# A change to a kernel

A Trainium2 kernel in raw Bass. Each change is traced through the code before it is run; then its result is given, and at the end why.

## The inputs

The reference program's inputs, by name, type and shape:

~~~text
x: float32 [2048, 64]
adj: int32 [2048, 2048]
L0_gnn_W: float32 [64, 64]
L0_gnn_a: float32 [128, 1]
L1_gnn_w_k: float32 [64, 8]
L1_gnn_w_q: float32 [64, 8]
L2_gnn_W: float32 [64, 64]
L2_gnn_a: float32 [128, 1]
L3_gnn_W: float32 [64, 64]
L3_gnn_a: float32 [128, 1]
~~~

## The kernel

This version passes the check below. Parts that the changes do not touch are left out, as marked.

~~~python
from contextlib import ExitStack
import concourse.bass as bass
from concourse import mybir
ALU = mybir.AluOpType
# ... lines 5 to 10 stand in the diff
    PART = 128
    F = 64
    N = x_in.shape[1] // F * PART
    NT = N // PART
    GT = 4
    NG = NT // GT
    GW = GT * PART
    FV = F + 1
    E = 8
    NL = 3
    LW = 2 * F + 2
    STACK = 9 * E
# ... lines 23 to 31 stand in the diff
        def sem(name):
            return ctx.enter_context(nc.semaphore(name))
        adj = sb("adj", [PART, NG, NT, GW], U8)
        prob = sb("prob", [PART, NG, NT, GW], F32)
        x = sb("x", [PART, NT, F], F32)
        y = sb("y", [PART, NT, F], F32)
        val = sb("val", [PART, 2, NT, FV], F32)
        wts = sb("wts", [F, NL * LW + 2 * E], F32)
        a_rep = [prob[0:F, 0, al, 0:PART + 2] for al in range(NL)]
        w_src = sb("w_src", [F, NL, PART], F32)
        w_ext = sb("w_ext", [F, NL, F + 2], F32)
# ... lines 43 to 67 stand in the diff
        q_stack = y[:, :, :].bitcast(BF16)[:, :, 0:STACKM]
        mx = sb("mx", [PART, 3, NT], F32)
# ... lines 70 to 76 stand in the diff
            return slice(g * GT, (g + 1) * GT)
        SLOT = [0, 1, 0]
        x_loaded = sem("x_loaded")
        w_loaded = sem("w_loaded")
        adj_loaded = [sem(f"adj_loaded{n}") for n in range(NG * 4)]
        stored = sem("stored")
        zeroed = sem("zeroed")
        ident_ready = sem("ident_ready")
        consts_ready = sem("consts_ready")
        arep_ready = sem("arep_ready")
        wa_done = sem("wa_done")
# ... lines 88 to 94 stand in the diff
        dmax_one = sem("dmax_one")
        dmax_spread = sem("dmax_spread")
        dmax_ready = sem("dmax_ready")
        shift_ready = sem("shift_ready")
        tr_done = sem("tr_done")
        xT_ready = sem("xT_ready")
        wh_done = sem("wh_done")
        src_done = sem("src_done")
        d_ready = sem("d_ready")
        relu_ready = sem("relu_ready")
        r_ready = sem("r_ready")
        b_ready = sem("b_ready")
# ... lines 107 to 112 stand in the diff
        neg_ready = sem("neg_ready")
        e_ready = sem("e_ready")
        y0_ready = sem("y0_ready")
        y_ready = sem("y_ready")
# ... lines 117 to 125 stand in the diff
        kq_step = sem("kq_step")
# ... lines 127 to 142 stand in the diff
            if layer == 0:
                return 2 * g
            if layer == "h":
                return 2 * g + 1
            return 2 * NG + (layer - 1) * NG + g
        def turn_at(al, g):
            return {0: 0, "h": 1, 1: 2, 2: 3}[al] * NG + g
        LAYER = [0, 2, 3]
        TERM = [1.0, 0.5, 0.0, 1.0 / 6.0]
        block = ctx.enter_context(nc.Block())
        @block.sync
        def _(sp):
            sp.dma_start(x[:, :, :], x_in.rearrange("p (t f) -> p t f", f=F)).then_inc(x_loaded, 16)
            sp.dma_start(wts[:, :], weights_in).then_inc(w_loaded, 16)
            for g in range(NG):
                sp.wait_ge(x_ready, 3 * NG + g + 1)
                sp.dma_start(out[:, g * GT * F:(g + 1) * GT * F],
                             x[:, tiles(g), :].rearrange("p t f -> p (t f)")).then_inc(stored, 16)
            sp.wait_ge(stored, 16 * NG)
        def norm_pool(pool, i, is_h):
            b = i % 2
            pool.wait_ge(mv_ready, i + 1)
            if is_h:
# ... lines 166 to 179 stand in the diff
            for g in range(NG):
                for c in range(4):
                    pool.dma_start(adj[:, g, 4 * c:4 * c + 4, :],
                                   adj_in[g, :, 4 * c * GW:(4 * c + 4) * GW].rearrange("p (t i) -> p t i", i=GW),
                                   max_dma_last_dim=8192).then_inc(adj_loaded[4 * g + c], 16)
                    if g == 0 and c == 0:
# ... lines 186 to 191 stand in the diff
            for layer in range(1, 4):
                for g in range(NG):
# ... lines 194 to 200 stand in the diff
            act.wait_ge(d_ready, k + 1)
            act.activation(b_col[:, al % 2, tiles(g)], d_col[:, tiles(g)], ACT.Exp, bias=shift[:, al, 2:3],
                           scale=1.0 - slopes[al]).then_inc(b_ready, 1)
            act.activation(val[:, SLOT[al], tiles(g), F], d_col[:, tiles(g)], ACT.Exp, bias=shift[:, al, 3:4],
                           scale=slopes[al]).then_inc(weight_ready, 1)
        def row_act(act, al, g):
            k = al * NG + g
            act.wait_ge(src_done, k + 1)
            act.activation(r_row[:, g, :], psum[:, SRC, :], ACT.Relu, bias=shift[:, al, 1:2],
                           scale=1.0 - slopes[al]).then_inc(relu_ready, 1)
            act.wait_ge(relu_ready, k + 1)
            act.activation(r_row[:, g, :], r_row[:, g, :], ACT.Exp, scale=-1.0).then_inc(r_ready, 1)
        def elu_act(act, al, g):
            k = al * NG + g
            act.wait_ge(h_ready, k + 1)
# ... lines 216 to 232 stand in the diff
                    act.wait_ge(stackT_done, 2 * g + which + 1)
                    act.activation(dst[0:STACKM, g, :], turned_stack(which), ACT.Copy).then_inc(stackT_ready, 1)
            for g in range(NG):
                act.wait_ge(mT_done, g + 1)
# ... lines 237 to 247 stand in the diff
        def _(act):
# ... lines 249 to 269 stand in the diff
                    layer1_act(act)
# ... lines 271 to 280 stand in the diff
                    dve.wait_ge(adj_loaded[4 * g + jt // 4], 16)
            dve.scalar_tensor_tensor(out=prob[:, g, jt, :], in0=r_row[:, g, :], scalar=b_col[:, al % 2, jt:jt + 1],
                                     in1=adj[:, g, jt, :], op0=ALU.max, op1=ALU.mult).then_inc(p_ready, 1)
        def elu_dve(dve, al, g, step):
            k = al * NG + g
            b = k % 2
            a = acc(g)
            if step == 0:
                dve.wait_ge(acc_done, k + 1)
                dve.reciprocal(rinv[:, tiles(g)], a[:, :, F]).then_inc(rinv_ready, 1)
            if step == 1:
                dve.wait_ge(rinv_ready, k + 1)
                dve.tensor_tensor(h[:, b], a[:, :, 0:F], rinv[:, tiles(g)].unsqueeze(2).to_broadcast([PART, GT, F]),
                                  ALU.mult).then_inc(h_ready, 1)
            if step == 2:
                dve.wait_ge(h_ready, k + 1)
                dve.scalar_tensor_tensor(out=y[:, tiles(g), :], in0=h[:, b], scalar=0.0, in1=x[:, tiles(g), :],
                                         op0=ALU.max, op1=ALU.add).then_inc(y0_ready, 1)
            if step == 3:
                dve.wait_ge(e_ready, k + 1)
                dve.wait_ge(y0_ready, k + 1)
                dve.scalar_tensor_tensor(out=y[:, tiles(g), :], in0=e[:, b], scalar=-1.0, in1=y[:, tiles(g), :],
                                         op0=ALU.add, op1=ALU.add).then_inc(y_ready, 1)
        def norm_dve(dve, i, g, step, src, dst, given, count, done):
            b = i % 2
            if step == 0:
                dve.wait_ge(given, count)
                for q in range(GT):
                    last = dve.bn_stats(stats[:, b, q, :], src[:, g * GT + q, 0:F])
                last.then_inc(stats_ready, 1)
            if step == 1:
                dve.wait_ge(stats_ready, i + 1)
                for q in range(GT):
                    last = dve.bn_aggr(mv[:, b, q, :], stats[:, b, q, :])
# ... lines 315 to 323 stand in the diff
            norm_dve(dve, norm_at(layer, g), g, step, y, x, y_ready, layer * NG + g + 1, x_ready)
        def d_dve(dve, al, g):
            dve.wait_ge(wh_done, al * NG + g + 1)
            dve.tensor_copy(d_col[:, tiles(g)], wh(g if al == 0 else WH)[:, :, F + 1]).then_inc(d_ready, 1)
        def values_dve(dve, al, g):
            dve.wait_ge(weight_ready, al * NG + g + 1)
# ... lines 330 to 335 stand in the diff
            n = 6 * g
            dve.tensor_copy(kq[:, 0], src).then_inc(kq_step, 1)
            for a in range(3):
                n += 1
                dve.wait_ge(kq_step, n)
                dve.tensor_copy(kq_part[:, a], kq[:, a]).then_inc(kq_step, 1)
                if a < 2:
                    n += 1
                    dve.wait_ge(kq_step, n)
                    dve.tensor_tensor(kq[:, a + 1], kq[:, a], kq_part[:, a], ALU.subtract).then_inc(kq_step, 1)
            dve.wait_ge(kq_step, n + 1)
            ks = k_stack[:, tiles(g), 0:STACK].rearrange("p t (a c e) -> p t a c e", a=3, c=3)
            qs = q_stack[:, tiles(g), 0:STACK].rearrange("p t (a c e) -> p t a c e", a=3, c=3)
            for a in range(3):
                dve.tensor_copy(ks[:, :, a, :, :], kq_part[:, a, :, 0:E].unsqueeze(2).to_broadcast([PART, GT, 3, E]))
                last = dve.tensor_copy(qs[:, :, :, a, :],
                                       kq_part[:, a, :, E:2 * E].unsqueeze(2).to_broadcast([PART, GT, 3, E]))
# ... lines 353 to 394 stand in the diff
                dve.tensor_copy(k_stack[:, :, STACK + a], mx[:, a, :]).then_inc(m_step, 1)
                if a < 2:
# ... lines 397 to 410 stand in the diff
                    product_dve(dve, n, g)
                    if n == 3:
                        for step in range(3):
                            layer_norm_dve(dve, 1, g, step)
                        d_dve(dve, 1, g)
                        values_dve(dve, 1, g)
        @block.vector
# ... lines 418 to 427 stand in the diff
                o = al * LW + 2 * F
                dve.tensor_copy(w_ext[:, al, 0:F], wts[:, al * LW:al * LW + F])
                dve.tensor_copy(a_rep[al][:, 0:PART], wts[:, o:o + 1].to_broadcast([F, PART]))
                last = dve.tensor_copy(a_rep[al][:, PART:PART + 2], wts[:, o:o + 2])
            last.then_inc(arep_ready, 1)
            dve.wait_ge(wa_done, 1)
            for al in range(NL):
                wa = psum[0:F, 5 + al, 0:PART + 2]
                dve.tensor_copy(w_src[:, al, :], wa[:, 0:PART])
                last = dve.tensor_copy(w_ext[:, al, F:F + 2], wa[:, PART:PART + 2])
            last.then_inc(wcopy_ready, 1)
# ... lines 439 to 445 stand in the diff
            dve.tensor_reduce(dmax[:, :], d_col[:, :], AX_X, ALU.max).then_inc(dmax_part, 1)
            dve.wait_ge(dmax_turned, 1)
            dve.tensor_reduce(dmax1[:, :], psum[0:1, MISC, 0:PART], AX_X, ALU.max).then_inc(dmax_one, 1)
            dve.wait_ge(dmax_spread, 1)
            dve.tensor_copy(shift[:, 0, 0:1], psum[:, MISC, 384:385]).then_inc(dmax_ready, 1)
            dve.wait_ge(dmax_ready, 1)
            for al in range(NL):
                if al == 1:
                    dve.wait_ge(bound_ready, 1)
                c = shift[:, al, 0:1]
                dve.tensor_scalar(shift[:, al, 1:2], c, 1.0 - slopes[al], None, ALU.mult).then_inc(shift_ready, 1)
                dve.tensor_scalar(shift[:, al, 2:3], c, slopes[al] - 1.0, None, ALU.mult).then_inc(shift_ready, 1)
                dve.tensor_scalar(shift[:, al, 3:4], c, -slopes[al], None, ALU.mult).then_inc(shift_ready, 1)
            for g in range(NG):
                values_dve(dve, 0, g)
            for al in range(NL):
                for g in range(NG):
                    for jt in range(NT):
# ... lines 464 to 468 left out
                if al != 1:
                    for jt in range(NT):
# ... lines 471 to 473 left out
        def turn_pe(pe, n, src, g, given, count):
            pe.wait_ge(given, count)
            if n > 0:
                pe.wait_ge(xT_ready, n)
            for q in range(GT):
                last = pe.transpose(psum[0:F, TR, q * PART:(q + 1) * PART], src[:, g * GT + q, 0:F], ident[:, :])
            last.then_inc(tr_done, 1)
        def wh_pe(pe, al, g):
            k = al * NG + g
            pe.wait_ge(xT_ready, turn_at(al, g) + 1)
# ... lines 484 to 505 stand in the diff
            if al == 1:
# ... lines 507 to 533 stand in the diff
            return last
        def layer1_pe(pe):
            for g in range(NG):
                pe.wait_ge(stacks_ready, g + 1)
                if g == 0:
                    pe.wait_ge(relu_ready, NG)
                for which, stack in ((0, k_stack), (1, q_stack)):
                    if g > 0:
# ... lines 542 to 600 stand in the diff
            src_pe(pe, al, g)
        @block.tensor
        def _(pe):
            pe.wait_ge(arep_ready, 1)
            pe.wait_ge(w_loaded, 16)
            for al in range(NL):
                last = pe.matmul(psum[0:F, 5 + al, 0:PART + 2], wts[:, al * LW + F:al * LW + 2 * F], a_rep[al],
                                 start=True, stop=True)
            last.then_inc(wa_done, 1)
            pe.wait_ge(ident_ready, 1)
            pe.wait_ge(x_loaded, 16)
            pe.wait_ge(wcopy_ready, 1)
            for g in range(NG):
                turn_pe(pe, turn_at(0, g), x, g, x_loaded, 16)
                wh_pe(pe, 0, g)
            pe.wait_ge(wsq_ready, 1)
# ... lines 617 to 623 stand in the diff
            for g in range(NG):
                src_pe(pe, 0, g)
            for al in range(NL):
                for g in range(NG):
                    group_sums_pe(pe, al, g)
                if al == 0:
                    group_pe(pe, 0, NG - 1)
                    layer1_pe(pe)
def kernel(x, adj, L0_gnn_W, L0_gnn_a, L1_gnn_w_k, L1_gnn_w_q, L2_gnn_W, L2_gnn_a, L3_gnn_W, L3_gnn_a):
    import numpy as np
    import concourse.bacc as bacc
# ... lines 635 to 637 left out
    part, group = 128, 512
    x_rows = np.ascontiguousarray(np.asarray(x).reshape(n // part, part, f).transpose(1, 0, 2)).reshape(part, -1)
    adj_t = np.ascontiguousarray(np.asarray(adj).T.reshape(n // part, part, n // group, group).transpose(2, 1, 0, 3))
    adj_t = adj_t.reshape(n // group, part, -1)
    columns = []
    for w, a in ((L0_gnn_W, L0_gnn_a), (L2_gnn_W, L2_gnn_a), (L3_gnn_W, L3_gnn_a)):
# ... lines 644 to 650 stand in the diff
    out = nc.dram_tensor("out_rows", x_rows.shape, _mybir.dt.float32, kind="ExternalOutput").ap()
    graph_layers(nc, *args, out, slopes=(0.2, 0.2, 0.01))
    got = run_bass_kernel_spmd(nc, [arrays], core_ids=[0]).results[0]["out_rows"]
    return np.ascontiguousarray(np.asarray(got).reshape(part, n // part, f).transpose(1, 0, 2)).reshape(n, f)
~~~

## The check

Each version is built for the chip and then run in the instruction-level simulator with its race detector on. The run must end, and the outputs must be finite and agree with the reference within bounds. A version can fail by a data race, a semaphore race, a deadlock, NaN or inf, wrong values, a read of memory that it has not written, or a refusal by the build. The simulator fills memory that was never written with NaN and refuses most reads of bytes that still belong to an earlier tile.

## Change 1, to the kernel above

~~~diff
--- before.py
+++ after.py
@@ -5,6 +5,8 @@
 ACT = mybir.ActivationFunctionType
 F32 = mybir.dt.float32
 BF16 = mybir.dt.bfloat16
+F16 = mybir.dt.float16
+F8 = mybir.dt.float8e4
 U8 = mybir.dt.uint8
 AX_X = mybir.AxisListType.X
 def graph_layers(nc, x_in, adj_in, weights_in, out, slopes):
@@ -23,9 +25,12 @@
     STACKM = STACK + 3
     SCORE_SCALE = 1.0 / float(E) ** 0.5
     LN_EPS = 1e-5
-    NORM_SCALE = 2.0 ** 40
-    LN_BOUND = 2.0801
-    HALF_LN_SCALE = 0.5 * 40 * 0.6931471805599453
+    LENGTH_BOUND = float(F) ** 0.5 * 1.001
+    HALF = F * 2
+    VP = 2 * FV
+    PART_SCALE = 2.0 ** 12
+    LN_PART_SCALE = 12 * 0.6931471805599453
+    HIDE = 2.0 ** 40
     with ExitStack() as ctx:
         def sb(name, shape, dt):
             return ctx.enter_context(nc.sbuf_tensor(name, shape, dt))
@@ -43,25 +48,32 @@
         w_dst2 = sb("w_dst2", [F, NL], F32)
         ident = sb("ident", [PART, PART], F32)
         identb = sb("identb", [PART, PART], BF16)
+        hide = sb("hide", [PART, PART], BF16)
         ones = sb("ones", [F, PART], F32)
-        cst = sb("cst", [PART, 4], F32)
-        xT = sb("xT", [F, NG, GW], F32)
+        cst = sb("cst", [PART, 2], F32)
+        powers = sb("powers", [PART, 2, GT], F32)
+        xT = sb("xT", [PART, NG, GW], F32)
+        sumsT = sb("sumsT", [FV, 2, GW], F32)
         r_row = sb("r_row", [PART, NG, GW], F32)
         stackT = r_row[:, :, :].rearrange("p g i -> p (g i)").bitcast(BF16).rearrange("p (w g i) -> p w g i", w=2, g=NG)
         kT, qT = stackT[0:STACKM, 0], stackT[0:STACKM, 1]
+        prob16 = prob[:, :, :, :].bitcast(F16).rearrange("p g t (a i) -> p g t a i", a=2)
+        val16 = val[:, :, :, :].bitcast(F16)
+        hidden = adj[:, :, :, :].bitcast(F8)
+        row_max = xT
         d_col = sb("d_col", [PART, NT], F32)
         b_col = sb("b_col", [PART, 2, NT], F32)
         dmax = sb("dmax", [PART, 1], F32)
         dmax1 = sb("dmax1", [1, 1], F32)
         shift = sb("shift", [PART, NL, 4], F32)
-        ln_norm = sb("ln_norm", [PART, NL], F32)
+        w_norm = sb("w_norm", [PART, NL], F32)
+        w_norm2 = sb("w_norm2", [PART, NL], F32)
         rinv = sb("rinv", [PART, NT], F32)
         h = sb("h", [PART, 2, GT, F], F32)
         e = sb("e", [PART, 2, GT, F], F32)
         stats = sb("stats", [PART, 2, GT, 6], F32)
         mv = sb("mv", [PART, 2, GT, 2], F32)
-        v, lnv, r0, sq, vsq, corr, rstd = (sb(n, [PART, 2, GT], F32) for n in
-                                           ("v", "lnv", "r0", "sq", "vsq", "corr", "rstd"))
+        v, rstd = (sb(n, [PART, 2, GT], F32) for n in ("v", "rstd"))
         kq = sb("kq", [PART, 3, GT, 2 * E], F32)
         kq_part = sb("kq_part", [PART, 3, GT, 2 * E], BF16)
         k_stack = sb("k_stack", [PART, NT, STACKM], BF16)
@@ -70,7 +82,11 @@
         psum = ctx.enter_context(nc.psum_tensor("psum", [PART, 8, 512], F32))
         TR, SRC, WH, MISC = 4, 5, 6, 7
         def acc(b):
-            return psum[:, b, 0:GT * FV].rearrange("p (t f) -> p t f", f=FV)
+            return psum[:, 2 + b % 2, 0:GT * FV].rearrange("p (t f) -> p t f", f=FV)
+        def first_sums(q):
+            return psum[:, q // 2, (q % 2) * VP:(q % 2) * VP + HALF + 1]
+        def product_sums(k, q):
+            return psum[:, k % 2, q * HALF:(q + 1) * HALF]
         def wh(b):
             return psum[:, b, 0:GT * (F + 2)].rearrange("p (t f) -> p t f", f=F + 2)
         def tiles(g):
@@ -88,7 +104,7 @@
         wcopy_ready = sem("wcopy_ready")
         wsq_ready = sem("wsq_ready")
         wnorm_done = sem("wnorm_done")
-        lnnorm_ready = sem("lnnorm_ready")
+        wnorm_ready = sem("wnorm_ready")
         bound_ready = sem("bound_ready")
         dmax_part = sem("dmax_part")
         dmax_turned = sem("dmax_turned")
@@ -107,6 +123,8 @@
         weight_ready = sem("weight_ready")
         val_ready = sem("val_ready")
         p_ready = sem("p_ready")
+        sums_done = sem("sums_done")
+        sumsT_ready = sem("sumsT_ready")
         acc_done = sem("acc_done")
         rinv_ready = sem("rinv_ready")
         h_ready = sem("h_ready")
@@ -117,9 +135,7 @@
         stats_ready = sem("stats_ready")
         mv_ready = sem("mv_ready")
         v_ready = sem("v_ready")
-        lnv_ready = sem("lnv_ready")
-        r0_ready = sem("r0_ready")
-        newton = sem("newton")
+        rstd_ready = sem("rstd_ready")
         x_ready = sem("x_ready")
         hn_ready = sem("hn_ready")
         kq_done = sem("kq_done")
@@ -127,16 +143,25 @@
         stacks_ready = sem("stacks_ready")
         stackT_done = sem("stackT_done")
         stackT_ready = sem("stackT_ready")
+        parts_step = sem("parts_step")
+        hidden_ready = sem("hidden_ready")
+        adj_back = sem("adj_back")
         max_scores = sem("max_scores")
+        rowmax_ready = sem("rowmax_ready")
+        rowmax_turned = sem("rowmax_turned")
         mx_ready = sem("mx_ready")
         m_step = sem("m_step")
         mT_done = sem("mT_done")
         mT_ready = sem("mT_ready")
         scores_done = sem("scores_done")
         exp_done = sem("exp_done")
+        part_act = sem("part_act")
+        part_dve = sem("part_dve")
         pa_ready = sem("pa_ready")
         va_done = sem("va_done")
-        va_rinv = sem("va_rinv")
+        va_read = sem("va_read")
+        rows_ready = sem("rows_ready")
+        va_part = sem("va_part")
         va_ready = sem("va_ready")
         res_ready = sem("res_ready")
         def norm_at(layer, g):
@@ -166,14 +191,8 @@
                 pool.tensor_scalar(v[:, b, :], mv[:, b, :, 1], float(F), 1e-24, ALU.mult, ALU.max).then_inc(v_ready, 1)
             else:
                 pool.tensor_scalar(v[:, b, :], mv[:, b, :, 1], LN_EPS, None, ALU.add).then_inc(v_ready, 1)
-            pool.wait_ge(r0_ready, i + 1)
-            pool.tensor_tensor(sq[:, b, :], r0[:, b, :], r0[:, b, :], ALU.mult).then_inc(newton, 1)
-            pool.wait_ge(newton, 4 * i + 1)
-            pool.tensor_tensor(vsq[:, b, :], sq[:, b, :], v[:, b, :], ALU.mult).then_inc(newton, 1)
-            pool.wait_ge(newton, 4 * i + 2)
-            pool.tensor_scalar(corr[:, b, :], vsq[:, b, :], -0.5, 1.5, ALU.mult, ALU.add).then_inc(newton, 1)
-            pool.wait_ge(newton, 4 * i + 3)
-            pool.tensor_tensor(rstd[:, b, :], corr[:, b, :], r0[:, b, :], ALU.mult).then_inc(newton, 1)
+            pool.wait_ge(v_ready, i + 1)
+            pool.tensor_tensor(rstd[:, b, :], v[:, b, :], powers[:, 0, :], ALU.pow).then_inc(rstd_ready, 1)
         @block.gpsimd
         def _(pool):
             pool.memset(ident[:, :], 0.0).then_inc(zeroed, 1)
@@ -186,6 +205,10 @@
                         pool.wait_ge(zeroed, 1)
                         pool.affine_select(out=ident[:, :], in_=ident[:, :], compare_op=ALU.not_equal, fill=1.0,
                                            base=0, pattern=[[-1, PART]], channel_multiplier=1).then_inc(ident_ready, 1)
+            pool.wait_ge(wnorm_ready, 1)
+            pool.tensor_tensor(w_norm2[:, 1:NL], w_norm[:, 1:NL], powers[:, 1, 0:NL - 1], ALU.pow).then_inc(wnorm_ready, 1)
+            pool.wait_ge(wnorm_ready, 2)
+            pool.tensor_scalar(shift[:, 1:NL, 0], w_norm2[:, 1:NL], LENGTH_BOUND, 1e-6, ALU.mult, ALU.add).then_inc(bound_ready, 1)
             for g in range(NG):
                 norm_pool(pool, norm_at(0, g), False)
                 norm_pool(pool, norm_at("h", g), True)
@@ -194,7 +217,7 @@
                     norm_pool(pool, norm_at(layer, g), False)
         def turned_act(act, n, g):
             act.wait_ge(tr_done, n + 1)
-            act.activation(xT[:, g, :], psum[0:F, TR, :], ACT.Copy).then_inc(xT_ready, 1)
+            act.activation(xT[0:F, g, :], psum[0:F, TR, :], ACT.Copy).then_inc(xT_ready, 1)
         def weights_act(act, al, g):
             k = al * NG + g
             act.wait_ge(shift_ready, 3 * (al + 1))
@@ -216,17 +239,24 @@
             act.activation(e[:, k % 2], h[:, k % 2], ACT.Relu, scale=-1.0).then_inc(neg_ready, 1)
             act.wait_ge(neg_ready, k + 1)
             act.activation(e[:, k % 2], e[:, k % 2], ACT.Exp, scale=-1.0).then_inc(e_ready, 1)
-        def norm_act(act, i, is_h):
-            b = i % 2
-            act.wait_ge(v_ready, i + 1)
-            act.activation(lnv[:, b, :], v[:, b, :], ACT.Ln, scale=NORM_SCALE if is_h else 1.0).then_inc(lnv_ready, 1)
-            act.wait_ge(lnv_ready, i + 1)
-            act.activation(r0[:, b, :], lnv[:, b, :], ACT.Exp, scale=-0.5,
-                           bias=cst[:, 1:2] if is_h else cst[:, 0:1]).then_inc(r0_ready, 1)
         def next_inputs_act(act, al, g):
             turned_act(act, turn_at(al, g), g)
             weights_act(act, al, g)
             row_act(act, al, g)
+        def hide_act(act, g):
+            act.wait_ge(p_ready, (g + 1) * NT)
+            for c in range(4):
+                t = slice(4 * c, 4 * c + 4)
+                act.activation(hidden[:, g, t, :], adj[:, g, t, :], ACT.Copy, bias=-1.0, saturate=False).then_inc(hidden_ready, 1)
+        def show_act(act, g):
+            for c in range(4):
+                t = slice(4 * c, 4 * c + 4)
+                act.activation(adj[:, g, t, :], hidden[:, g, t, :], ACT.Copy, bias=1.0).then_inc(adj_back, 1)
+        def sums_act(act, k):
+            act.wait_ge(sums_done, k + 1)
+            if k > 1:
+                act.wait_ge(acc_done, k - 1)
+            act.activation(sumsT[:, k % 2, :], psum[0:FV, k % 2, :], ACT.Copy).then_inc(sumsT_ready, 1)
         def layer1_act(act):
             for g in range(NG):
                 for which, dst in ((0, kT), (1, qT)):
@@ -237,11 +267,21 @@
                 act.activation(kT[0:STACKM, g, :], turned_stack(g % 2), ACT.Copy).then_inc(mT_ready, 1)
             for n in range(NG * NT // 2):
                 act.wait_ge(scores_done, n + 1)
-                pair = psum[:, 2 + 2 * (n % 3):4 + 2 * (n % 3), :]
-                act.activation(pair, pair, ACT.Exp, scale=SCORE_SCALE).then_inc(exp_done, 1)
-            for g in range(NG):
-                norm_act(act, norm_at(1, g), False)
+                act.activation(pair(n), pair(n), ACT.Exp, scale=SCORE_SCALE, bias=cst[:, 1:2]).then_inc(exp_done, 1)
+                if part_by_act(n):
+                    act.wait_ge(exp_done, n + 1)
+                    act.activation(attention(n)[:, :, 0, :], pair(n), ACT.Copy).then_inc(part_act, 1)
+            for g in range(NG):
+                show_act(act, g)
+            for g in range(NG):
                 next_inputs_act(act, 1, g)
+        def pair(n):
+            return psum[:, 2 + 2 * (n % 3):4 + 2 * (n % 3), :]
+        def attention(n):
+            g, c = divmod(n, NT // 2)
+            return prob16[:, g, 2 * c:2 * c + 2]
+        def part_by_act(n):
+            return n % 4 != 3
         def turned_stack(which):
             return psum[0:STACKM, [SRC, MISC][which], :].bitcast(BF16)[:, 0:GW]
         @block.scalar
@@ -249,21 +289,17 @@
             act.wait_ge(consts_ready, 1)
             for g in range(NG):
                 turned_act(act, turn_at(0, g), g)
-            act.wait_ge(wnorm_done, 1)
-            act.activation(ln_norm[:, 1:NL], psum[:, MISC, 256:256 + NL - 1], ACT.Ln, bias=cst[:, 2:3]).then_inc(lnnorm_ready, 1)
-            act.wait_ge(lnnorm_ready, 1)
-            act.activation(shift[:, 1:NL, 0], ln_norm[:, 1:NL], ACT.Exp, scale=0.5, bias=cst[:, 3:4]).then_inc(bound_ready, 1)
             for g in range(NG):
                 weights_act(act, 0, g)
             for g in range(NG):
                 row_act(act, 0, g)
             for al in range(NL):
                 for g in range(NG):
+                    sums_act(act, al * NG + g)
                     elu_act(act, al, g)
-                    norm_act(act, norm_at(LAYER[al], g), False)
                     if al == 0:
-                        norm_act(act, norm_at("h", g), True)
                         turned_act(act, turn_at("h", g), g)
+                        hide_act(act, g)
                     if al == 1:
                         next_inputs_act(act, 2, g)
                 if al == 0:
@@ -271,10 +307,12 @@
         def block_dve(dve, al, g, jt):
             if jt == 0:
                 dve.wait_ge(r_ready, al * NG + g + 1)
+                if al > 0:
+                    dve.wait_ge(adj_back, 4 * (g + 1))
                 if al == 1:
                     dve.wait_ge(va_done, 3 * NG + g + 1)
                 if al == 2:
-                    dve.wait_ge(acc_done, NG + g + 1)
+                    dve.wait_ge(sums_done, NG + g + 1)
             if jt % GT == 0:
                 dve.wait_ge(b_ready, al * NG + jt // GT + 1)
                 if al == 0:
@@ -315,9 +353,9 @@
                 last.then_inc(mv_ready, 1)
             if step == 2:
                 dve.wait_ge(mv_ready, i + 1)
-                dve.wait_ge(newton, 4 * (i + 1))
+                dve.wait_ge(rstd_ready, i + 1)
                 for q in range(GT):
-                    last = dve.tensor_scalar(dst[:, g * GT + q, 0:F], src[:, g * GT + q, 0:F], mv[:, b, q, 0:1],
+                    last = dve.tensor_scalar(dst[:, g * GT + q, :], src[:, g * GT + q, 0:F], mv[:, b, q, 0:1],
                                              rstd[:, b, q:q + 1], ALU.subtract, ALU.mult)
                 last.then_inc(done, 1)
         def layer_norm_dve(dve, layer, g, step):
@@ -330,6 +368,14 @@
             v_g = val[:, SLOT[al], tiles(g), :]
             dve.tensor_tensor(v_g[:, :, 0:F], wh(g if al == 0 else WH)[:, :, 0:F],
                               v_g[:, :, F:F + 1].to_broadcast([PART, GT, F]), ALU.mult).then_inc(val_ready, 1)
+        def split_rows_dve(dve, g):
+            dve.wait_ge(hn_ready, g + 1)
+            rows = y[:, tiles(g), :]
+            v16 = val16[:, 1, tiles(g), :]
+            dve.tensor_scalar(v16[:, :, 0:F], rows, PART_SCALE, None, ALU.mult).then_inc(parts_step, 1)
+            dve.wait_ge(parts_step, 2 * g + 1)
+            dve.scalar_tensor_tensor(out=v16[:, :, F:HALF], in0=rows, scalar=PART_SCALE, in1=v16[:, :, 0:F],
+                                     op0=ALU.mult, op1=ALU.subtract).then_inc(parts_step, 1)
         def keys_dve(dve, g):
             src = psum[:, WH, 0:GT * 2 * E].rearrange("p (t f) -> p t f", f=2 * E)
             dve.wait_ge(kq_done, g + 1)
@@ -353,42 +399,66 @@
             last = dve.memset(q_stack[:, tiles(g), STACK:STACKM], 1.0)
             last.then_inc(stacks_ready, 1)
         def group_step_dve(dve, al, g, jt):
-            if jt < 4:
-                elu_dve(dve, al, g, jt)
-            if jt in (4, 5, 8):
-                layer_norm_dve(dve, LAYER[al], g, {4: 0, 5: 1, 8: 2}[jt])
-            if al == 0 and jt in (9, 10, 13):
-                norm_dve(dve, norm_at("h", g), g, {9: 0, 10: 1, 13: 2}[jt], x, val[:, 1], x_ready, g + 1, hn_ready)
+            if 2 <= jt < 6:
+                elu_dve(dve, al, g, jt - 2)
+            if jt in (6, 7, 10):
+                layer_norm_dve(dve, LAYER[al], g, {6: 0, 7: 1, 10: 2}[jt])
+            if al == 0 and jt in (11, 12, 14):
+                norm_dve(dve, norm_at("h", g), g, {11: 0, 12: 1, 14: 2}[jt], x, y, x_ready, g + 1, hn_ready)
             if al == 0 and jt == 15:
+                split_rows_dve(dve, g)
                 keys_dve(dve, g)
-            if al == 1 and jt == 10:
+            if al == 1 and jt == 11:
                 d_dve(dve, 2, g)
-            if al == 1 and jt == 11:
+            if al == 1 and jt == 12:
                 values_dve(dve, 2, g)
         def product_dve(dve, n, g):
             k = n * NG + g
-            a = acc(k % 2)
-            dst = val[:, n % 2, tiles(g), 0:F]
+            b = k % 2
+            rows = h[:, b]
+            v16 = val16[:, n % 2, tiles(g), :]
             dve.wait_ge(va_done, k + 1)
             if n == 0:
-                dve.reciprocal(rinv[:, tiles(g)], a[:, :, F]).then_inc(va_rinv, 1)
-                dve.wait_ge(va_rinv, g + 1)
-            dve.tensor_tensor(dst, a[:, :, 0:F], rinv[:, tiles(g)].unsqueeze(2).to_broadcast([PART, GT, F]),
-                              ALU.mult).then_inc(va_ready, 1)
+                for c in range(2):
+                    sums = psum[:, c, 0:2 * VP].rearrange("p (t f) -> p t f", f=VP)
+                    dve.reciprocal(rinv[:, g * GT + 2 * c:g * GT + 2 * c + 2], sums[:, :, HALF])
+                    last = dve.tensor_reduce(e[:, b, 2 * c:2 * c + 2, :], sums[:, :, 0:HALF].rearrange("p t (a f) -> p t f a", a=2),
+                                             AX_X, ALU.add)
+            else:
+                last = dve.tensor_reduce(e[:, b], psum[:, b, :].rearrange("p (t a f) -> p t f a", t=GT, a=2), AX_X, ALU.add)
+            last.then_inc(va_read, 1)
+            dve.wait_ge(va_read, k + 1)
+            dve.tensor_tensor(rows, e[:, b], rinv[:, tiles(g)].unsqueeze(2).to_broadcast([PART, GT, F]),
+                              ALU.mult).then_inc(rows_ready, 1)
+            dve.wait_ge(rows_ready, k + 1)
+            if n < 3:
+                dve.tensor_copy(v16[:, :, 0:F], rows).then_inc(va_part, 1)
+                dve.wait_ge(va_part, k + 1)
+                dve.tensor_tensor(v16[:, :, F:HALF], rows, v16[:, :, 0:F], ALU.subtract).then_inc(va_ready, 1)
             if n == 2:
                 return
             before = x if n == 0 else y
-            dve.wait_ge(va_ready, k + 1)
             if n > 0:
                 dve.wait_ge(res_ready, (NG if n == 3 else 0) + g + 1)
-            dve.scalar_tensor_tensor(out=y[:, tiles(g), :], in0=dst, scalar=TERM[n], in1=before[:, tiles(g), :],
-                                     op0=ALU.mult, op1=ALU.add).then_inc(y_ready if n == 3 else res_ready, 1)
+            dve.scalar_tensor_tensor(out=y[:, tiles(g), :], in0=rows, scalar=TERM[n] / PART_SCALE,
+                                     in1=before[:, tiles(g), :], op0=ALU.mult,
+                                     op1=ALU.add).then_inc(y_ready if n == 3 else res_ready, 1)
         def layer1_dve(dve):
-            for i in range(NT):
-                dve.wait_ge(max_scores, i + 1)
-                dve.tensor_reduce(mx[:, 0, i:i + 1], psum[:, 4 * (i % 2):4 * (i % 2) + 4, :], mybir.AxisListType.XY,
+            for n in range(NT * 2):
+                jt, half = divmod(n, 2)
+                scores = psum[:, 2 * (n % 4):2 * (n % 4) + 2, :]
+                run = row_max[:, 2 * half:2 * half + 2, :]
+                dve.wait_ge(max_scores, n + 1)
+                if jt == 0:
+                    dve.tensor_copy(run, scores).then_inc(rowmax_ready, 1)
+                else:
+                    dve.wait_ge(rowmax_ready, n - 1)
+                    dve.tensor_tensor(run, scores, run, ALU.max).then_inc(rowmax_ready, 1)
+            for g in range(NG):
+                dve.wait_ge(rowmax_turned, g + 1)
+                dve.tensor_reduce(mx[:, 0, tiles(g)], psum[:, g, :].rearrange("p (t j) -> p t j", j=PART), AX_X,
                                   ALU.max, negate=True).then_inc(mx_ready, 1)
-            dve.wait_ge(mx_ready, NT)
+            dve.wait_ge(mx_ready, NG)
             for a in range(3):
                 if a:
                     dve.wait_ge(m_step, 2 * a)
@@ -397,14 +467,18 @@
                     dve.wait_ge(m_step, 2 * a + 1)
                     dve.tensor_tensor(mx[:, a + 1, :], mx[:, a, :], k_stack[:, :, STACK + a],
                                       ALU.subtract).then_inc(m_step, 1)
-            for g in range(NG):
-                for c in range(NT // 2):
-                    n = g * NT // 2 + c
+            for n in range(NG * NT // 2):
+                g, c = divmod(n, NT // 2)
+                to = attention(n)
+                if part_by_act(n):
+                    dve.wait_ge(part_act, n + 1 - n // 4)
+                else:
                     dve.wait_ge(exp_done, n + 1)
-                    dve.tensor_tensor(prob[:, g, 2 * c:2 * c + 2, :], psum[:, 2 + 2 * (n % 3):4 + 2 * (n % 3), :],
-                                      adj[:, g, 2 * c:2 * c + 2, :], ALU.mult).then_inc(pa_ready, 1)
-                    if g > 0 and c == 3:
-                        product_dve(dve, 0, g - 1)
+                    dve.tensor_copy(to[:, :, 0, :], pair(n)).then_inc(part_dve, 1)
+                    dve.wait_ge(part_dve, n // 4 + 1)
+                dve.tensor_tensor(to[:, :, 1, :], pair(n), to[:, :, 0, :], ALU.subtract).then_inc(pa_ready, 1)
+                if g > 0 and c == 2:
+                    product_dve(dve, 0, g - 1)
             product_dve(dve, 0, NG - 1)
             for n in range(1, 4):
                 for g in range(NG):
@@ -418,10 +492,10 @@
         def _(dve):
             dve.memset(ones[:, :], 1.0)
             dve.memset(cst[:, 0:1], 0.0)
-            dve.memset(cst[:, 1:2], HALF_LN_SCALE)
-            dve.memset(cst[:, 2:3], 1e-12)
-            dve.memset(cst[:, 3:4], LN_BOUND)
-            dve.memset(val[:, 1, :, F:FV], 1.0)
+            dve.memset(cst[:, 1:2], LN_PART_SCALE)
+            dve.memset(powers[:, 0, :], -0.5)
+            dve.memset(powers[:, 1, :], 0.5)
+            dve.memset(val16[:, 1, :, HALF:HALF + 1], 1.0)
             dve.memset(k_stack[:, :, STACK:STACKM], 0.0).then_inc(consts_ready, 1)
             dve.wait_ge(w_loaded, 16)
             for al in range(NL):
@@ -439,7 +513,10 @@
             dve.wait_ge(wcopy_ready, 1)
             dve.tensor_tensor(w_dst2[:, :], w_ext[:, :, F + 1], w_ext[:, :, F + 1], ALU.mult).then_inc(wsq_ready, 1)
             dve.wait_ge(ident_ready, 1)
+            dve.tensor_scalar(hide[:, :], ident[:, :], HIDE, None, ALU.mult)
             dve.tensor_copy(identb[:, :], ident[:, :]).then_inc(consts_ready, 1)
+            dve.wait_ge(wnorm_done, 1)
+            dve.tensor_copy(w_norm[:, 1:NL], psum[:, MISC, 256:256 + NL - 1]).then_inc(wnorm_ready, 1)
             for g in range(NG):
                 d_dve(dve, 0, g)
             dve.wait_ge(d_ready, NG)
@@ -484,22 +561,22 @@
             if al > 0 and g > 0:
                 pe.wait_ge(val_ready, k)
             for q in range(GT):
-                last = pe.matmul(wh(g if al == 0 else WH)[:, q, :], xT[:, g, q * PART:(q + 1) * PART], w_ext[:, al, :],
+                last = pe.matmul(wh(g if al == 0 else WH)[:, q, :], xT[0:F, g, q * PART:(q + 1) * PART], w_ext[:, al, :],
                                  start=(q == 0), stop=(q == GT - 1), skip_group_check=True)
             last.then_inc(wh_done, 1)
         def src_pe(pe, al, g):
             k = al * NG + g
             if k > 0:
                 pe.wait_ge(relu_ready, k)
-            pe.matmul(psum[:, SRC, :], w_src[:, al, :], xT[:, g, :], start=True, stop=True).then_inc(src_done, 1)
+            pe.matmul(psum[:, SRC, :], w_src[:, al, :], xT[0:F, g, :], start=True, stop=True).then_inc(src_done, 1)
         def group_pe(pe, al, g):
             if al == 0:
-                turn_pe(pe, turn_at("h", g), val[:, 1], g, hn_ready, g + 1)
+                turn_pe(pe, turn_at("h", g), y, g, hn_ready, g + 1)
                 pe.wait_ge(xT_ready, turn_at("h", g) + 1)
                 if g > 0:
                     pe.wait_ge(stacks_ready, g)
                 for q in range(GT):
-                    last = pe.matmul(psum[:, WH, q * 2 * E:(q + 1) * 2 * E], xT[:, g, q * PART:(q + 1) * PART],
+                    last = pe.matmul(psum[:, WH, q * 2 * E:(q + 1) * 2 * E], xT[0:F, g, q * PART:(q + 1) * PART],
                                      wts[:, NL * LW:NL * LW + 2 * E], start=(q == 0), stop=(q == GT - 1),
                                      skip_group_check=True)
                 last.then_inc(kq_done, 1)
@@ -507,27 +584,37 @@
                 turn_pe(pe, turn_at(2, g), x, g, x_ready, 2 * NG + g + 1)
                 wh_pe(pe, 2, g)
                 src_pe(pe, 2, g)
+        def turn_back_pe(pe, k):
+            pe.wait_ge(sumsT_ready, k + 1)
+            if k > 1:
+                pe.wait_ge(h_ready, k - 1)
+            for q in range(GT):
+                last = pe.transpose(acc(k)[:, q, :], sumsT[:, k % 2, q * PART:(q + 1) * PART], ident[0:FV, 0:FV])
+            last.then_inc(acc_done, 1)
         def group_sums_pe(pe, al, g):
+            k = al * NG + g
             for jt in range(NT):
-                pe.wait_ge(p_ready, (al * NG + g) * NT + jt + 1)
+                pe.wait_ge(p_ready, k * NT + jt + 1)
                 if jt % GT == 0:
                     pe.wait_ge(val_ready, al * NG + jt // GT + 1)
                 if jt == 0 and al == 0:
                     pe.wait_ge(val_ready, NG)
                 if jt == 0 and al == 1:
-                    pe.wait_ge(va_ready, 4 * NG)
-                if jt == 0 and al == 2:
-                    pe.wait_ge(h_ready, NG + g + 1)
-                for q in range(GT):
-                    last = pe.matmul(acc(g)[:, q, :], prob[:, g, jt, q * PART:(q + 1) * PART], val[:, SLOT[al], jt, :],
-                                     start=(jt == 0 and q == 0), stop=(jt == NT - 1 and q == GT - 1),
-                                     skip_group_check=True)
-                if jt == (13 if al == 0 else 8):
+                    pe.wait_ge(va_read, 4 * NG)
+                if jt == 0 and k > 1:
+                    pe.wait_ge(sumsT_ready, k - 1)
+                last = pe.matmul(psum[0:FV, k % 2, :], val[:, SLOT[al], jt, :], prob[:, g, jt, :],
+                                 start=(jt == 0), stop=(jt == NT - 1))
+                if jt == 1 and (g > 0 or al == 2):
+                    turn_back_pe(pe, k - 1)
+                if jt == (14 if al == 0 else 10):
                     if g > 0:
                         group_pe(pe, al, g - 1)
                     elif al == 2:
                         group_pe(pe, 1, NG - 1)
-            last.then_inc(acc_done, 1)
+            last.then_inc(sums_done, 1)
+            if g == NG - 1 and al != 1:
+                turn_back_pe(pe, k)
         def turn_stack_pe(pe, which, g, stack):
             for q in range(GT):
                 last = pe.transpose(turned_stack(which)[:, q * PART:(q + 1) * PART], stack[:, g * GT + q, :], identb[:, :])
@@ -542,59 +629,69 @@
                         pe.wait_ge(stackT_ready, 2 * g - 1 + which)
                     turn_stack_pe(pe, which, g, stack).then_inc(stackT_done, 1)
             pe.wait_ge(stackT_ready, 2 * NG)
-            for i in range(NT):
-                if i == 0:
+            pe.wait_ge(hidden_ready, 4 * NG)
+            for n in range(NT * 2):
+                jt, half = divmod(n, 2)
+                if n == 0:
                     pe.wait_ge(h_ready, NG)
-                if i > 1:
-                    pe.wait_ge(mx_ready, i - 1)
-                for c in range(NG):
-                    last = pe.matmul(psum[:, 4 * (i % 2) + c, :], kT[0:STACK, i // GT, (i % GT) * PART:(i % GT + 1) * PART],
-                                     qT[0:STACK, c, :], start=True, stop=True)
+                if n > 3:
+                    pe.wait_ge(rowmax_ready, n - 3)
+                for a in range(2):
+                    last = scores_pe(pe, psum[:, 2 * (n % 4) + a, :], jt, 2 * half + a, STACK)
                 last.then_inc(max_scores, 1)
+            pe.wait_ge(rowmax_ready, 2 * NT)
+            for g in range(NG):
+                for q in range(GT):
+                    last = pe.transpose(psum[:, g, q * PART:(q + 1) * PART], row_max[:, g, q * PART:(q + 1) * PART],
+                                        ident[:, :])
+                last.then_inc(rowmax_turned, 1)
             for g in range(NG):
                 pe.wait_ge(m_step, 5)
                 if g > 1:
                     pe.wait_ge(mT_ready, g - 1)
                 turn_stack_pe(pe, g % 2, g, k_stack).then_inc(mT_done, 1)
             pe.wait_ge(mT_ready, NG)
-            for g in range(NG):
-                for c in range(NT // 2 + 2):
-                    if c < NT // 2:
-                        n = g * NT // 2 + c
-                        if n > 2:
-                            pe.wait_ge(pa_ready, n - 2)
-                        for a in range(2):
-                            jt = 2 * c + a
-                            last = pe.matmul(psum[:, 2 + 2 * (n % 3) + a, :],
-                                             qT[:, jt // GT, (jt % GT) * PART:(jt % GT + 1) * PART], kT[:, g, :],
-                                             start=True, stop=True)
-                        last.then_inc(scores_done, 1)
-                    if c >= 2:
-                        pe.wait_ge(pa_ready, g * NT // 2 + c - 1)
-                        if c == 2 and g > 1:
-                            pe.wait_ge(va_ready, g - 1)
-                        for a in range(2):
-                            jt = 2 * (c - 2) + a
-                            for q in range(GT):
-                                last = pe.matmul(acc(g % 2)[:, q, :], prob[:, g, jt, q * PART:(q + 1) * PART],
-                                                 val[:, 1, jt, :], start=(jt == 0 and q == 0),
-                                                 stop=(jt == NT - 1 and q == GT - 1), skip_group_check=True)
-                last.then_inc(va_done, 1)
+            pairs = NT // 2
+            for n in range(NG * pairs + 2):
+                if n < NG * pairs:
+                    if n > 2:
+                        pe.wait_ge(pa_ready, n - 2)
+                    for a in range(2):
+                        last = scores_pe(pe, psum[:, 2 + 2 * (n % 3) + a, :], 2 * (n % pairs) + a, n // pairs, STACKM)
+                    last.then_inc(scores_done, 1)
+                if n >= 2:
+                    g, c = divmod(n - 2, pairs)
+                    pe.wait_ge(pa_ready, n - 1)
+                    if c == 0 and g > 0:
+                        pe.wait_ge(va_read, g)
+                    for jt in (2 * c, 2 * c + 1):
+                        for q in range(GT):
+                            for a in range(2):
+                                last = pe.matmul(first_sums(q), prob16[:, g, jt, a, q * PART:(q + 1) * PART],
+                                                 val16[:, 1, jt, 0:HALF + 1], start=(jt == 0 and q % 2 == 0 and a == 0),
+                                                 stop=(jt == NT - 1 and a == 1), skip_group_check=True)
+                    if c == pairs - 1:
+                        last.then_inc(va_done, 1)
             for n in range(1, 4):
                 for g in range(NG):
                     k = n * NG + g
-                    pe.wait_ge(va_ready, k - 1)
+                    pe.wait_ge(va_read, max(k - 1, NG))
                     for q in range(GT):
                         for jt in range(NT):
                             if g == 0 and q == 0 and jt % GT == 0:
                                 pe.wait_ge(va_ready, (n - 1) * NG + jt // GT + 1)
-                            last = pe.matmul(acc(k % 2)[:, q, 0:F], prob[:, g, jt, q * PART:(q + 1) * PART],
-                                             val[:, (n + 1) % 2, jt, 0:F], start=(jt == 0 and q == 0),
-                                             stop=(jt == NT - 1 and q == GT - 1), skip_group_check=True)
+                            for a in range(2):
+                                last = pe.matmul(product_sums(k, q), prob16[:, g, jt, a, q * PART:(q + 1) * PART],
+                                                 val16[:, (n + 1) % 2, jt, 0:HALF], start=(q == 0 and jt == 0 and a == 0),
+                                                 stop=(jt == NT - 1 and a == 1), skip_group_check=True)
                     last.then_inc(va_done, 1)
                     if n == 3 and g > 0:
                         inputs_pe(pe, 1, g - 1)
             inputs_pe(pe, 1, NG - 1)
+        def scores_pe(pe, to, jt, g, rows):
+            pe.matmul(to, hide[:, :], hidden[:, g, jt, :], start=True, stop=False)
+            return pe.matmul(to, qT[0:rows, jt // GT, (jt % GT) * PART:(jt % GT + 1) * PART], kT[0:rows, g, :],
+                             start=False, stop=True)
         def inputs_pe(pe, al, g):
             turn_pe(pe, turn_at(al, g), x, g, x_ready, NG * (LAYER[al] - 1) + g + 1)
             wh_pe(pe, al, g)
@@ -617,7 +714,7 @@
             pe.wait_ge(consts_ready, 1)
             pe.matmul(psum[:, MISC, 256:256 + NL - 1], ones[:, :], w_dst2[:, 1:NL], start=True, stop=True).then_inc(wnorm_done, 1)
             pe.wait_ge(dmax_part, 1)
-            pe.wait_ge(lnnorm_ready, 1)
+            pe.wait_ge(wnorm_ready, 1)
             pe.transpose(psum[0:1, MISC, 0:PART], dmax[:, :], ident[:, :]).then_inc(dmax_turned, 1)
             pe.wait_ge(dmax_one, 1)
             pe.matmul(psum[:, MISC, 384:385], ones[0:1, :], dmax1[:, :], start=True, stop=True).then_inc(dmax_spread, 1)
@@ -644,7 +741,7 @@
         w, a = np.asarray(w), np.asarray(a)
         columns += [w, w.T, a.reshape(2, f).T]
     weights = np.ascontiguousarray(np.concatenate(columns + [np.asarray(L1_gnn_w_k), np.asarray(L1_gnn_w_q)], axis=1))
-    nc = bacc.Bacc("TRN2", target_bir_lowering=False, num_devices=1)
+    nc = bacc.Bacc("TRN2", target_bir_lowering=False, num_devices=1, dynamic_dma_scratch_size=4096)
     arrays = {"x_rows": x_rows, "adj_t": adj_t, "weights": weights}
     args = [nc.dram_tensor(name, a.shape, _mybir.dt.from_np(a.dtype), kind="ExternalInput").ap()
             for name, a in arrays.items()]
~~~

### Trace

1. The diff in order.
- Constants: F16, F8, LENGTH_BOUND, HALF=128, VP=130, PART_SCALE, HIDE.
- Buffers: new `hide`, `powers`, `sumsT`, `w_norm`, `w_norm2`. `xT` grows to 128 partitions. Aliases are `prob16`, `val16`, `hidden` (on `adj`) and `row_max` (on `xT`). The Newton buffers go.
- PSUM: `acc` moves to banks 2 and 3; `first_sums` and `product_sums` use banks 0 and 1.
- Pool: `pow` replaces Ln/Exp/Newton, and Pool writes the bound.
- ACT: `hide_act`, `show_act`, `sums_act`, and a biased Exp plus high part.
- DVE: step indices shift; `split_rows_dve`, a new product, a running maximum, and high/low attention parts.
- PE: transposed sums with `turn_back_pe`, a masked `scores_pe`, and split products.
- Host: `dynamic_dma_scratch_size=4096`.

2. Space. The jt tests reach 15, and four 4-tile chunks cover each group; taking NT=16 and NG=4, bytes per partition are: adj 32768, prob 131072, x and y 8192, val 8320, wts 1624, w_src 1536, w_ext 792, w_dst2 12, ident 512, identb and hide 512, ones 512, cst and powers 40, xT 8192, sumsT 4096, r_row 8192, h and e 4096, k_stack 2400, kq 768, kq_part 384, small ones about 850. The total is about 214.9 KB. The 16 KiB carveout would leave about 212,800, so the old scratch would not fit; 229376-4096, about 225,000, does. The adjacency loads are 16 DMAs of 128 runs of 2 KiB, a modest descriptor count. Whether the builder honours 4096 this way is not printed.

3. Weight norm. DVE copies MISC after `wnorm_done` and raises `wnorm_ready` to 1; Pool waits 1, takes the root, raises it to 2, waits 2 and writes `shift[:, 1:NL, 0]`. Can two increments meet wait 1? Pool's own follows DVE's, so no. `powers` was set earlier on DVE, before that increment. PE waits `wnorm_ready` 1 before rewriting MISC, so the bank is not shared. The root of the squared norm times 8.008 bounds a normalised row of 64 elements.

4. Norms. Pool waits `v_ready` i+1, then pow into `rstd`; DVE step 2 waits `rstd_ready` i+1. Reuse of rstd slot i%2 waits `mv_ready` i+1, which DVE issues after step 2 of i-2. v is at least 1e-5 or 1e-24, so pow(-0.5) stays finite. The Trainium skill does not say whether Pool's tensor_tensor takes `pow`; that remains a risk.

5. Transposed sums. Output is psum[0:65, k%2, :], 512 fp32, one bank; val is stationary with 65 columns. k=0 and k=1 overwrite wh banks 0 and 1 after `val_ready` NG. k=2 waits `sumsT_ready` 1; k=4 waits `va_read` 16 and `sumsT_ready` 3. `sums_act` k=2 waits `acc_done` 1, so sumsT slot 0 is free. `turn_back_pe` k=2 waits `h_ready` 1, so bank 2 has been read. Turning back happens at jt 1 of the next group, at the end for k=3 and k=11, and for k=7 at al=2, g=0. Every k appears once.

6. Is there a cycle at that delay? DVE issues blocks 0 and 1 before elu step 0 at jt 2, and of the current group's blocks PE needs only p_ready for jt 0 and 1 before turning back. For al=0, h-norm step 2 at jt 14 follows block 14 if block precedes step (464-468 are left out); PE enters `group_pe` at jt 14. ACT's turned copy is queued before the next `sums_act`, and its tr_done comes before that group's end. For al=2, g=0: LN step 2 at jt 10, PE inputs at 10, d at 11, b_ready wanted at 12, values at 12, val_ready wanted by PE at 12. That closes.

7. y as h-norm destination. It shares bytes with q_stack. `split_rows_dve` and PE's transpose read y tiles(g); `keys_dve` waits `kq_done`, which follows that transpose in PE order, and its kq_step waits put the DVE reads behind. val16 slot 1 gets columns 0:128 there and column 128 by memset, so 0:129 is all written. `stacks_ready`, later on DVE, hands it to PE.

8. Hiding. `hide_act` waits p_ready (g+1)*16, the last layer-0 reader of adj group g. It maps 1 to 0 and 0 to -1, exact in fp8, at equal byte width. PE waits hidden_ready 16 = 4 chunks x 4 groups. `show_act` runs after scores_done 32, hence after PE's last hidden read; DVE waits adj_back 4(g+1). `hide` is written before the DVE increments that stacks_ready carries. bf16 stationary with fp8 moving: no printed rule forbids it and the Trainium skill does not say, so it remains a build risk.

9. Running maximum. Scores n use banks 2(n%4) and the next. n=4 waits rowmax_ready 1; n=31 waits 28. DVE n=2 waits 1, its own half's previous write. First use: bank 0 and 1 were freed by sumsT, 2 and 3 by h_ready NG, 4 by xT, 5 and 7 by stackT_ready, 6 by stacks_ready. Transposes wait 32 and write banks 0 to 3; reduction over 128 columns gives mx in tile order. row_max covers all 128 partitions, written at jt 0 by copy. Masked entries are about -2^40, finite.

10. Attention. pair(n) is in banks 2 to 7; PE n=3 waits pa_ready 1. part_act for n=10 expects 11-2=9, and n=3 and 7 are the skipped ones: equal. part_dve at n=3 expects 1. Exp tops at 4096, within fp16. Each DVE operation has one PSUM input. Deadlock at g=1, c=0: PE at n=10 issues scores 10 first, then waits va_read 1; DVE reaches n=10, then product 0, whose va_done 1 came at PE n=9. It closes.

11. First sums. `start` occurs at q=0 and q=2, jt 0, a=0. By the Trainium skill's PSUM page first_mm clears the bank's bits, so q=1 and q=3 overwrite on first touch, then add. Columns 0:129 and 130:259 are disjoint. Later products start only at q=0, in bank k%2. k=4 and 5 wait va_read 4, since n=0 used both banks; k=6 waits 5.

12. Product arithmetic. Sums carry 2^24, rinv 2^-12, rows 2^12, and the result is scaled by TERM/2^12. va_read, rows_ready and va_part each count k+1. n=1 reads slot 0 and writes slot 1; n=2 the reverse; n=3 reads slot 0 while ACT and values write slot 1. Its last split is skipped, and val_ready or va_ready waits never exceed 12.

13. Weighing. No race, cycle or wrong count was found. The riskiest new access is the adj bytes rewritten as fp8 and back, closed by `dve.wait_ge(adj_back, 4 * (g + 1))` together with the scores_done waits. Leftover risk is builder legality: Pool `pow`, mixed fp8/bf16, `saturate=False`. The forecast is a pass, with a build refusal as the main alternative.

Verdict before the run: it passes the check (chance of passing: 77 in 100).

### Result

The version passed the check.

## Why change 1 passed

A near version failed with a semaphore race:

~~~text
SemaphoreRace: Activation (I-308) increments semaphore 178:first_part from 4 to 5 and is not ordered after DVE (I-1102)'s wait for it >= 4, which can be met by DVE (I-1100) (incremented it to 4) and also by this update: on hardware the wait may pass after either.
~~~

From that version to this one:

~~~diff
--- before.py
+++ after.py
@@ -156,5 +156,6 @@
         scores_done = sem("scores_done")
         exp_done = sem("exp_done")
-        first_part = sem("first_part")
+        part_act = sem("part_act")
+        part_dve = sem("part_dve")
         pa_ready = sem("pa_ready")
         va_done = sem("va_done")
@@ -270,5 +271,5 @@
                 if part_by_act(n):
                     act.wait_ge(exp_done, n + 1)
-                    act.activation(attention(n)[:, :, 0, :], pair(n), ACT.Copy).then_inc(first_part, 1)
+                    act.activation(attention(n)[:, :, 0, :], pair(n), ACT.Copy).then_inc(part_act, 1)
             for g in range(NG):
                 show_act(act, g)
@@ -470,8 +471,10 @@
                 g, c = divmod(n, NT // 2)
                 to = attention(n)
-                if not part_by_act(n):
+                if part_by_act(n):
+                    dve.wait_ge(part_act, n + 1 - n // 4)
+                else:
                     dve.wait_ge(exp_done, n + 1)
-                    dve.tensor_copy(to[:, :, 0, :], pair(n)).then_inc(first_part, 1)
-                dve.wait_ge(first_part, n + 1)
+                    dve.tensor_copy(to[:, :, 0, :], pair(n)).then_inc(part_dve, 1)
+                    dve.wait_ge(part_dve, n // 4 + 1)
                 dve.tensor_tensor(to[:, :, 1, :], pair(n), to[:, :, 0, :], ALU.subtract).then_inc(pa_ready, 1)
                 if g > 0 and c == 2:
~~~

The weakest place is the split of each attention pair. ACT writes the high part for most n and DVE for n = 3, 7, 11 and so on, since `part_by_act` is `n % 4 != 3`. The DVE subtraction must not read that part before it lands.

The near version counted both writers on `first_part`. At n = 3, DVE's own copy raised it from 3 to 4 and DVE waited for 4. ACT's copy for n = 4 needs only scores 4, which PE issues after `pe.wait_ge(pa_ready, n - 2)`, that is 2. Nothing orders it after DVE's copy for n = 3. ACT copies 0, 1, 2 and 4 could therefore also make 4, which is what the message reports. The subtraction could then read the high part before DVE's copy of it was complete; that harm was not run.

Now `part_act` and `part_dve` each have one incrementing engine. ACT's count by n is n + 1 less the skipped n // 4, so `dve.wait_ge(part_act, n + 1 - n // 4)` asks 3 at n = 2, 4 at n = 4 and 24 at n = 30. `dve.wait_ge(part_dve, n // 4 + 1)` asks 1 at n = 3 and 8 at n = 31. The deciding rule, that no other unordered increment may meet a wait, comes from the message. The simulator pass proves nothing about the chip.

The trace in hindsight. The forecast was right. Step 10 came nearest: its recount for n = 10, 11 - 2 = 9, and for n = 3, 1, are correct. It tested the counts, but never asked whether one semaphore had two unordered incrementing engines, the fault that the separate names prevent. Step 6 rested on left-out lines for the order of block and step. Steps 2, 4 and 8 left guesses about the scratch size, Pool `pow`, and a bf16 operand with an fp8 one; the result settles that this build accepts them and that the simulator's values agree, not what a chip does.

To carry over. When two engines take turns producing parts that one consumer awaits, check for each wait whether a later turn of the other engine can supply the count first; with one semaphore per producer, recount each wait over that producer's own turns.
